# A change to a kernel

A Trainium2 kernel in raw Bass. Each change is traced through the code before it is run; then its result is given, and at the end why.

## The inputs

From the reference program:

~~~python
kernel_name = 'mk_flamingo_gated_d1_seqx_r4_3bbf6c'
~~~

The reference program's inputs, by name, type and shape:

~~~text
x: float32 [16, 256, 256]
ctx_1024: float32 [16, 256, 256]
g_xattn: float32 [1]
g_ffn: float32 [1]
L0_xattn_Wq: float32 [256, 256]
L0_xattn_bq: float32 [256]
L0_xattn_Wk: float32 [256, 256]
L0_xattn_bk: float32 [256]
L0_xattn_Wv: float32 [256, 256]
L0_xattn_bv: float32 [256]
L0_xattn_Wo: float32 [256, 256]
L0_xattn_bo: float32 [256]
L0_ffn_w_router: float32 [256, 8]
L0_ffn_w1: float32 [8, 256, 512]
L0_ffn_w3: float32 [8, 256, 512]
L0_ffn_w2: float32 [8, 512, 256]
L0_ffn_ws1: float32 [256, 512]
L0_ffn_ws3: float32 [256, 512]
L0_ffn_ws2: float32 [512, 256]
~~~

## The kernel

This version passes the check below. Parts that the changes do not touch are left out, as marked.

~~~python
from contextlib import ExitStack
import numpy as np
import concourse.bass as bass
from concourse import mybir
F32 = mybir.dt.float32
F32R = mybir.dt.float32r
I32 = mybir.dt.int32
U32 = mybir.dt.uint32
ALU = mybir.AluOpType
ACT = mybir.ActivationFunctionType
AX = mybir.AxisListType.X
P = 128
NB, L, E = 16, 256, 256
H, D = 16, 16
NX, HID = 8, 512
TC = L // P
EC = E // P
FC = HID // P
NTOK = NB * L
R = 3
RV = 4
RX = 7
RC = 2
AHEAD = 4
W_ORDER = (1, 0, 2, 3)
# ... lines 26 to 31 stand in the diff
TR = 256
TS = TR // P
REG = NTOK + 2 * TR
NT = (2 * NTOK) // TR + 2 * NX
NR = NT + 1
assert NT - (2 * NTOK) // TR == NB
MIX_FROM = 2
# ... lines 39 to 42 left out
WSZ = 2 * EC * HID + FC * E
W3O, W2O = EC * HID, 2 * EC * HID
NST = NTOK // P
NS = NTOK // TR
XW = E + 1
# ... lines 48 to 53 left out
C_MH = C_TI + NR
C_PAD = C_MH + 1
C_T2 = C_PAD + 1
C_T3 = C_T2 + NST
CW = C_T3 + NST
# ... lines 59 to 76 left out
def moved(e, sem, value):
    if isinstance(value, int) and value <= 0:
        return
    e.wait_ge(sem, value)
class Batch:
    def __init__(self, b):
        self.b = b
        self.slot = b % R
        self.turn = b // R
        self.v_slot = b % RV
        self.x_slot = b % RX
        self.c_slot = b % RC
    def n(self, per=1, k=0):
        return self.b * per + k
def build(nc, x, ctxT, gates, wT, bqk, bv, bo, wr, wall, cst, out):
    with ExitStack() as keep:
        def sem(name):
# ... lines 94 to 100 stand in the diff
        x2_d = nc.dram_tensor("x2_d", (NB, P, TC * E), F32, kind="Internal").ap()
        K = sb(keep, "consts", [P, CW])
        ident = K[:, C_ID:C_ID + P]
        gt = sb(keep, "gates_sb", [P, 2])
        gate = sb(keep, "gate_tanh", [P, 2])
# ... lines 106 to 110 left out
        tab = sb(keep, "table", [1, TW], I32)
        spare_v = sb(keep, "spare_v", [P, 1])
        spare_p = sb(keep, "spare_p", [P, 2])
        zero = sb(keep, "zero_rows", [P, XW])
        wts = sb(keep, "router_wts", [P, NST, 2])
        with ExitStack() as a:
            wt_h = sb(a, "wt_h", [P, 3, EC, E], F32R)
            wt_l = sb(a, "wt_l", [P, 3, EC, E], F32R)
            bqk_s = sb(a, "bqk_s", [P, 4])
            bv_s = sb(a, "bv_s", [P, EC, P])
            c_s = sb(a, "c_s", [P, EC, L])
            xn_s = sb(a, "xn_s", [P, TC, E])
            xnT_h = sb(a, "xnT_h", [P, EC, L], F32R)
            xnT_l = sb(a, "xnT_l", [P, EC, L], F32R)
            c_h = [sb(a, f"c_h{i}", [P, EC, L], F32R) for i in range(RC)]
            c_l = [sb(a, f"c_l{i}", [P, EC, L], F32R) for i in range(RC)]
            qk_s = sb(a, "qk_s", [P, 8, L], F32R)
            q4 = [sb(a, f"q4_{i}", [P, H // 2, L], F32R) for i in range(R)]
            k4 = [sb(a, f"k4_{i}", [P, H // 2, L], F32R) for i in range(R)]
            x_s = [sb(a, f"x_{i}", [P, TC, E]) for i in range(RX)]
            v_s = [sb(a, f"v_{i}", [P, TC, H, PVW]) for i in range(RV)]
# ... lines 132 to 138 left out
            gbo = sb(a, "gated_bo", [P, E])
# ... lines 140 to 144 left out
            wt_raw = pT[:, 0:4, :]
# ... lines 146 to 163 left out
            slot = sb(a, "slot_f", [P, TC, 2])
            slot_i = [sb(a, f"slot_i{i}", [P, TC, 2], I32) for i in range(2)]
        with ExitStack() as m:
# ... lines 167 to 188 left out
            o_o = [sb(m, f"oo_{i}", [P, TS, E]) for i in range(2)]
# ... lines 190 to 199 left out
        SS = keep.enter_context(nc.psum_tensor("bank_ss", [P, 1024], F32))
        SM = keep.enter_context(nc.psum_tensor("bank_sm", [P, 1024], F32))
        bank = [SS[:, 0:512], SS[:, 512:1024], SM[:, 0:512], SM[:, 512:1024]]
# ... lines 203 to 221 stand in the diff
        oq_ps = sem("oq_ps"); o_ok = sem("o_ok"); oT_ps = sem("oT_ps"); oTh_ok = sem("oTh_ok")
        oTl_ok = sem("oTl_ok"); op_ps = sem("op_ps"); xb_ok = sem("xb_ok")
        x2_ok = sem("x2_ok"); xn2_ok = sem("xn2_ok"); x2_st = sem("x2_st"); xT_st = sem("xT_st")
        xn2T_ps = sem("xn2T_ps"); xn2T_ok = sem("xn2T_ok"); lg_ps = sem("lg_ps"); lgc_ok = sem("lgc_ok"); pos_ok = sem("pos_ok"); lgd_ok = sem("lgd_ok")
        ex_ok = sem("ex_ok"); oh_ok = sem("oh_ok"); rk_ps = sem("rk_ps"); slot_ok = sem("slot_ok")
        sc_done = [sem(f"sc_done{k}") for k in range(2)]; acc_ok = sem("acc_ok")
        chain = sem("chain")
        cnt_ps = sem("cnt_ps"); tab_ok = sem("tab_ok"); ends_ok = sem("ends_ok"); z_first = sem("z_first"); z_done = sem("z_done"); z_pool = sem("z_pool");
        w_in = [sem(f"w_in{i}") for i in range(WP)]; w_used = sem("w_used"); w_ok = sem("w_ok")
        xg_in = sem("xg_in"); xs_in = [sem(f"xs_in{i}") for i in range(2)]; xt_ps = sem("xt_ps"); xh_ok = sem("xh_ok"); xl_ok = sem("xl_ok")
        h1_ps = sem("h1_ps"); h3_ps = sem("h3_ps"); sg_ok = sem("sg_ok"); g_ok = sem("g_ok")
        gh_ok = sem("gh_ok"); gl_ok = sem("gl_ok"); w2_ps = sem("w2_ps")
        y_ok = sem("y_ok"); y_st = sem("y_st"); to_in = sem("to_in"); go_ok = sem("go_ok"); tok_ok = sem("tok_ok"); x2_in = sem("x2_in")
        yg_in = [sem(f"yg_in{i}") for i in range(NB)]
        spare_ok = sem("spare_ok"); mix_ok = sem("mix_ok"); o_st = [sem(f"o_st{i}") for i in range(2)]
        block = keep.enter_context(nc.Block())
        def iterations(e, one):
            for i in range(-AHEAD, NB):
                one(i)
        def among_first(batch, n):
# ... lines 242 to 247 stand in the diff
            return (S, PAIRS - LATE + p) if p < LATE else (C, p - LATE)
        def parts(rows_d, first, n):
            return rows_d[bass.ds(first, n), :].rearrange("(t p) d -> p t d", p=P)
        def clear_behind(e, lists, done):
            for k in lists:
                z = e.value_load(tab[0:1, T_Z + k:T_Z + k + 1], min_val=0, max_val=NX * REG - 2 * TR)
                e.dma_start(xs_d[bass.ds(z, 2 * TR), :].rearrange("(t p) d -> p t d", p=P),
                            zero[:, :].unsqueeze(1).to_broadcast([P, 2 * TS, XW])).then_inc(done, 16)
        def mixed_at(j):
            first = max(0, 2 * (j - EARLY - MIX_FROM))
            return range(first, min(NB - 1, first + 2) if EARLY + MIX_FROM <= j < NB else first) if j < NB else range(NB - 1, NB)
        def part(i):
            return slice(i * WSZ // WP, (i + 1) * WSZ // WP)
        def stage(i, ahead):
            return Batch(i + ahead) if 0 <= i + ahead < NB else None
        @block.sync
        def _(sp):
            def load_x(n):
# ... lines 266 to 304 stand in the diff
                    sp.wait_ge(mT_ok, C.n(1, 1))
# ... lines 306 to 335 stand in the diff
            def load_shared(j, done=None):
                moved(sp, xl_ok, j - 1 if done is None else done)
                sp.wait_ge(xT_st, min(NB, j + 1) * 16)
# ... lines 339 to 347 left out
            store_turned(Batch(NB - 3))
            load_shared(2)
            store_x2(Batch(NB - 2))
# ... lines 351 to 375 left out
            def load_rows(u):
                r = tile_row(u)
                moved(sp, y_st, u * 32)
                sp.dma_start(to[:, :].unsqueeze(2), parts(xs_d, r, TR)[:, :, E:XW].bitcast(I32), allow_slow_non_contiguous=True).then_inc(to_in, 16)
# ... lines 380 to 404 left out
        def _(pe):
            def three(out, lhs, rhs, n, first=True, last=True):
                r = None
                for k in range(n):
                    (ah, al), (bh, bl) = lhs(k), rhs(k)
                    pe.matmul(out, ah, bh, start=first and k == 0, stop=False)
# ... lines 411 to 418 stand in the diff
            def transpose_x(g):
                pe.wait_ge(xg_in, g * 16 + 16)
                pe.wait_ge(xl_ok, g)
                for t in range(TS):
                    for k in range(EC):
                        r = pe.transpose(psX[:, k * TR + t * P:k * TR + (t + 1) * P], xg[:, t, k * P:(k + 1) * P], ident)
                r.then_inc(xt_ps, 1)
            def half_up(p, ps, off, done):
                for f in range(FC):
                    def weights(k):
                        at = slice(off + k * HID + f * P, off + k * HID + (f + 1) * P)
                        return w_h[p][:, at], w_l[p][:, at]
                    r = three(ps[f // 2][:, f % 2 * TR:(f % 2 + 1) * TR], weights,
                              lambda k: (xg_h[:, k, :], xg_l[:, k, :]), EC)
                r.then_inc(done, 1)
# ... lines 434 to 440 left out
            def down(g, p):
                pe.wait_ge(gl_ok, g + 1)
                pe.wait_ge(y_ok, g + 1)
                for t in range(TS):
                    r = three(psY[:, t * E:(t + 1) * E], lambda k: (gT_h[:, k, t * P:(t + 1) * P], gT_l[:, k, t * P:(t + 1) * P]),
                              lambda k: (w_h[p][:, W2O + k * E:W2O + (k + 1) * E],
                                         w_l[p][:, W2O + k * E:W2O + (k + 1) * E]), FC)
                r.then_inc(w2_ps, 1)
            def scores_to_exp(V, pv):
                if pv == 0:
                    pe.wait_ge(mrow, V.n(32, 32))
                moved(pe, exp_ok, V.n(PAIRS, pv - (V.b * PAIRS + pv > (NB - 1) * PAIRS - 2)))
                for half in range(TC):
                    for par in range(2):
                        own = slice(ROWS * par, ROWS * par + ROWS)
                        r = pe.matmul(exp_bank(V.b, pv)[:, par * 512 + half * L:par * 512 + (half + 1) * L],
                                      k4[V.slot][own, pv, half * P:(half + 1) * P], q4[V.slot][own, pv, :],
                                      start=True, stop=True)
# ... lines 459 to 469 stand in the diff
                r.then_inc(sm_ps, 1)
            def values(V, g):
# ... lines 472 to 478 stand in the diff
                    for i in range(4):
                        h = 4 * g + i
                        r = pe.matmul(OT[g % 2][PVW * i:PVW * (i + 1), :], v_s[V.v_slot][:, kc, h, :],
                                      pT[:, h % 8, kc * L:(kc + 1) * L], start=kc == 0, stop=kc == TC - 1)
                r.then_inc(pv_ps, 1)
            def transposes(bnk, src, done):
                for ic in range(EC):
                    for t in range(TC):
                        r = pe.transpose(bnk[:, ic * L + t * P:ic * L + (t + 1) * P],
                                         src[:, t, ic * P:(ic + 1) * P], ident)
                r.then_inc(done, 1)
# ... lines 490 to 495 left out
            def project(bnk, w, oc, src_h, src_l, done):
                three(bnk[:, oc * L:(oc + 1) * L],
                      lambda k: (wt_h[:, w, k, oc * P:(oc + 1) * P], wt_l[:, w, k, oc * P:(oc + 1) * P]),
                      lambda k: (src_h[:, k, :], src_l[:, k, :]), EC).then_inc(done, 1)
            def project_rows(bnk, t, src_h, src_l, high, rest, done):
                three(bnk[:, t * E:(t + 1) * E],
                      lambda k: (src_h[:, k, t * P:(t + 1) * P], src_l[:, k, t * P:(t + 1) * P]),
                      lambda k: (high[:, k, :], rest[:, k, :]), EC).then_inc(done, 1)
            def turn_max(C, S2):
# ... lines 505 to 509 left out
                for qc in range(TC):
                    r = pe.transpose(mT_p[:, qc * P:(qc + 1) * P], mx[C.slot][:, qc, :], ident)
                r.then_inc(mT_ps, 1)
            def turn_out(S):
                pe.wait_ge(o_ok, S.n(1, 1))
                transposes(T0, o_s, oT_ps)
            def project_out(S2):
                weights(S2, 3)
                pe.wait_ge(oTl_ok, S2.n(1, 1))
                for t in range(TC):
                    project_rows(T1, t, oT_h, oT_l, wo_h, wo_l, op_ps)
            def turn_norm(S2):
                pe.wait_ge(xn2_ok, S2.n(1, 1))
                pe.wait_ge(x2_ok, S2.n(1, 1))
# ... lines 524 to 530 stand in the diff
                        r = pe.matmul(lg_p[:, t * NX:(t + 1) * NX], xn2T[:, k, t * P:(t + 1) * P],
                                      wr_s[:, k, :], start=k == 0, stop=k == EC - 1)
                r.then_inc(lg_ps, 1)
            def rank(S3, at):
                pe.wait_ge(oh_ok, S3.n(1, 1))
                moved(pe, acc_ok, S3.n())
                ones, upper = K[:, C_ONE:C_ONE + P], K[:, C_UP:C_UP + P]
# ... lines 538 to 540 left out
            def one(i):
                A, B, C, S, S2, S3 = (stage(i, k) for k in (3, 1, 0, -1, -2, -3))
                for p in range(PAIRS):
                    V, pv = late_pair(C, S, p)
                    if V:
                        scores_to_exp(V, pv)
                    if B:
                        scores_to_max(B, p)
                    if p == 0 and C and not among_first(C, 1):
                        turn_max(C, S2)
                    if p == 0 and S:
                        values(S, 2)
                    if p == 1 and S3:
# ... lines 554 to 560 stand in the diff
                    if p == 2 and S:
                        values(S, 3)
                    if p == 2 and A:
                        pe.wait_ge(xn_ok, A.n(1, 1))
                        if C:
                            pe.wait_ge(mT_ok, C.n(1, 1))
                        if S2:
# ... lines 568 to 574 stand in the diff
                        project_out(S2)
                    if p == 3 and S3:
                        if A:
                            pe.wait_ge(kh_ok, A.n(1, 1))
                        else:
                            pe.wait_ge(vr_ok, NB)
# ... lines 581 to 583 left out
                    if p == 5 and S:
# ... lines 585 to 590 left out
                        if among_first(S, 1):
                            pe.wait_ge(gbo_ok, 1)
                        if C:
                            pe.wait_ge(mT_ok, C.n(1, 1))
# ... lines 595 to 620 stand in the diff
                            pe.wait_ge(o_ok, S.n(1, 1))
                        turn_norm(S2)
                if B and among_first(B, 1):
                    turn_max(B, None)
            iterations(pe, one)
            x13, x14, x15 = (Batch(NB - k) for k in (3, 2, 1))
# ... lines 627 to 649 left out
            pe.wait_ge(vr_ok, NB)
# ... lines 651 to 659 left out
            pe.matmul(T0[:, 0:NX], K[:, C_ONE:C_ONE + P], acc[:, 0, :], start=True, stop=True).then_inc(cnt_ps, 1)
# ... lines 661 to 674 left out
            def expert(k, p, before, tb, ends):
                pe.wait_ge(w_ok, k * WP + 2 * WP)
                tile(tb, p, before)
                te = ends if isinstance(ends, list) else [value(T_E, k + i, EARLY + 2, EARLY + NT) for i in range(ends)]
# ... lines 679 to 689 left out
            with pe.Fori(end + 1, end + (NB - EARLY)) as g:
                tile(g, SHARED, SHARED, routed=False)
            down(end + (NB - 1 - EARLY), SHARED)
# ... lines 693 to 707 stand in the diff
                    act.wait_ge(bo_ps, 1)
                act.wait_ge(ss_ps, V.n(PAIRS, pv + 1))
                moved(act, pv_ps, V.n(4, pv // 2 - 1))
                act.activation(pT[:, 2 * (pv % 4):2 * (pv % 4) + 2, :].rearrange("p h t -> p (h t)"),
                               exp_bank(V.b, pv)[:, :], ACT.Exp, scale=D ** -0.5).then_inc(exp_ok, 1)
            def head_out(V, g):
                if V:
                    act.wait_ge(pv_ps, V.n(4, g + 1))
                    moved(act, oq_ps, V.n(2, -2))
                    act.activation(oT_s[V.b % 2][:, g, :], OT[g % 2], ACT.Copy).then_inc(ot_ok, 1)
            def from_bank(dst, bnk, ps, b, used, count, done):
                act.wait_ge(ps, b.n(1, 1))
                moved(act, used, count)
                act.activation(dst[:, :, :], bnk[:, :].rearrange("p (c t) -> p c t", c=EC), ACT.Copy).then_inc(done, 1)
            def out_high(S):
                from_bank(oT_h, T0, oT_ps, S, op_ps, S.n(2), oTh_ok)
            def norm_out(S3):
                moved(act, xT_st, S3.n(16))
                from_bank(xn2T, T1, xn2T_ps, S3, lg_ps, S3.n(), xn2T_ok)
            def router_exp(S3):
                act.wait_ge(lgd_ok, S3.n(1, 1))
# ... lines 729 to 749 stand in the diff
                        moved(act, mrow, C.n(32))
                        act.activation(mT[:, :], mT_p, ACT.Copy, scale=-1.0).then_inc(mT_ok, 1)
                    if p == 1:
                        head_out(S, 2)
                    if p == 2 and A:
                        q_or_k(1, T2, k_ps, 0)
                    if p == 3:
                        head_out(S, 3)
                    if p == 3 and A:
                        from_bank(xnT_h, T0, xnT_ps, A, q_ps, A.n(2), xnTh_ok)
# ... lines 760 to 766 stand in the diff
                        out_high(S)
                def behind(p):
                    if p == 0 and S3:
                        norm_out(S3)
# ... lines 771 to 783 stand in the diff
                        act.activation(w_h0[:, part(n)], wraw[:, part(n)], ACT.Copy).then_inc(w_used, 1)
                    if i == NB - 1 and p == 1:
                        x_high_shared(0, 0)
                for p in range(PAIRS):
                    before(p)
                    V, pv = late_pair(C, S, p)
# ... lines 790 to 797 stand in the diff
                act.activation(xg_h[:, :, :], xsT[j % 2][:, :, :], ACT.Copy).then_inc(xh_ok, 1)
            def x_high_routed(g):
                act.wait_ge(xt_ps, g + 1)
                act.wait_ge(h3_ps, g)
                act.activation(xg_h[:, :, :], psX[:, :].rearrange("p (c t) -> p c t", c=EC), ACT.Copy).then_inc(xh_ok, 1)
# ... lines 803 to 808 left out
            def g_high(g):
                act.wait_ge(g_ok, g + 1)
                moved(act, w2_ps, g)
                act.activation(gT_h[:, :, :], gg[:, :, :], ACT.Copy).then_inc(gh_ok, 1)
            def y_early(g):
                act.wait_ge(w2_ps, g + 1)
                act.activation(ysh[:, g, :], psY[:, :], ACT.Copy).then_inc(y_ok, 1)
            def y_before(g, sent):
                act.wait_ge(w2_ps, g)
                moved(act, y_st, sent * 32)
                act.activation(y_s[:, :, :].rearrange("p t d -> p (t d)"), psY[:, :], ACT.Copy).then_inc(y_ok, 1)
# ... lines 820 to 880 left out
        def _(v):
            seen = {"k": 0}
            def mark(ins):
                seen["k"] += 1
                ins.then_inc(chain, 1)
# ... lines 886 to 889 left out
            def link(ins):
                mark(ins)
                settle()
# ... lines 893 to 907 stand in the diff
            def scale_gates():
                v.wait_ge(gate_ok, 1)
                link(v.tensor_scalar(gsc[:, 0:1], gate[:, 1:2], 1.0 / 3.0, None, ALU.mult))
# ... lines 911 to 921 stand in the diff
                for t in range(TC):
                    r = v.bn_stats(st[:, t, :], src[:, t, :])
                mark(r)
            def mean_and_variance(st, mv):
                settle(apart=True)
                for t in range(TC):
                    r = v.bn_aggr(mv[:, t, :], st[:, t, :])
                mark(r)
            def add_eps(mv, done):
                settle()
                v.tensor_scalar(mv[:, :, 1], mv[:, :, 1], 1e-5, None, ALU.add).then_inc(done, 1)
            def row_max(B, p):
                v.wait_ge(sm_ps, B.n(PAIRS, p + 1))
                if p == 0:
                    moved(v, mT_ps, B.n(1, 1 - R))
                v.tensor_reduce(mx[B.slot][:, :, :].rearrange("p t (r q) -> p r t q", r=2)[:, :, :, p],
                                max_bank(B.b, p)[:, :].rearrange("p (r t k) -> p r t k", r=2, t=TC), AX, ALU.max).then_inc(mx_ok, 1)
            def best_two(S3):
# ... lines 940 to 947 left out
                v.tensor_tensor(lgd[S3.slot][:, :, :], m8[:, :, :], m8[:, :, 0:1].to_broadcast([P, TC, NX]), ALU.subtract).then_inc(lgd_ok, 1)
            def masks(S3):
# ... lines 950 to 954 left out
                v.tensor_tensor(acc[:, 1, :], acc[:, 0, :], msk[:, 0, :], ALU.add).then_inc(oh_ok, 1)
            def positions(S3, at):
                v.wait_ge(rk_ps, S3.n(1, 1))
                v.tensor_tensor(pos[:, :, :], at.rearrange("p (t e) -> p t e", t=TC),
                                K[:, C_EB:C_EB + NX].unsqueeze(1).to_broadcast([P, TC, NX]), ALU.add).then_inc(pos_ok, 1)
                v.wait_ge(pos_ok, S3.n(1, 1))
                mark(v.tensor_tensor(pr[:, :, :, :], oh[:, :, :, :], pos[:, :, :].unsqueeze(2).to_broadcast([P, TC, 2, NX]), ALU.mult))
            def list_slots(S3):
# ... lines 963 to 965 left out
                v.tensor_copy(slot_i[S3.b % 2][:, :, :], slot[:, :, :]).then_inc(slot_ok, 1)
                v.tensor_tensor(acc[:, 0, :], acc[:, 1, :], msk[:, 1, :], ALU.add).then_inc(acc_ok, 1)
# ... lines 968 to 975 left out
            def residual(S2):
# ... lines 977 to 979 left out
                v.scalar_tensor_tensor(x2_s[:, :, :], T1[:, :].rearrange("p (t d) -> p t d", t=TC), gate[:, 0:1],
                                       x_s[S2.x_slot][:, :, :], ALU.mult, ALU.add).then_inc(x2_ok, 1)
# ... lines 982 to 1004 left out
            def out_low(S):
                v.wait_ge(oTh_ok, S.n(1, 1))
                low(oT_l[:, :, :], bank_chunks(T0), oT_h[:, :, :]).then_inc(oTl_ok, 1)
            def one(i):
                Eb, A, B, S, S2, S3, S4 = (stage(i, k) for k in (4, 3, 1, -1, -2, -3, -4))
# ... lines 1010 to 1020 left out
                def behind(p):
                    if p == 0 and Eb:
                        v.wait_ge(x_in[Eb.b % 2], 16 * (Eb.b // 2) + 16)
# ... lines 1024 to 1035 left out
                    if p == 3 and A:
                        v.wait_ge(xnTh_ok, A.n(1, 1))
                        low(xnT_l[:, :, :], bank_chunks(T0), xnT_h[:, :, :]).then_inc(xnTl_ok, 1)
# ... lines 1039 to 1048 left out
                    if i == NB - 1 and p in (0, 1, 3):
                        n = (0, 1, None, 2)[p]
                        v.wait_ge(w_used, n + 1)
                        v.tensor_tensor(w_l0[:, part(n)], wraw[:, part(n)], w_h0[:, part(n)].bitcast(F32), ALU.subtract).then_inc(w_ok, 1)
                    if i == NB - 1 and p == 2:
                        x_low_shared(0, 0)
                for p in range(PAIRS):
                    before(p)
                    if B:
# ... lines 1058 to 1072 stand in the diff
            def x_low_routed(g):
                v.wait_ge(xh_ok, g + 1)
                low(xg_l[:, :, :], psX[:, :].rearrange("p (c t) -> p c t", c=EC), xg_h[:, :, :]).then_inc(xl_ok, 1)
# ... lines 1076 to 1173 left out
            def add_late(j):
                v.wait_ge(w2_ps, end + (j + 1 - EARLY))
                v.scalar_tensor_tensor(x2a[:, j, :], psY[:, :], gsc[:, 0:1], x2a[:, j, :], ALU.mult, ALU.add).then_inc(y_ok, 1)
# ... lines 1177 to 1212 left out
        def _(po):
# ... lines 1214 to 1216 left out
            def cut(k, p, tiles=None, which=range(WP)):
                for i in which:
# ... lines 1219 to 1223 left out
                    po.tensor_tensor(w_l[p][:, part(i)], wraw[:, part(i)], w_h[p][:, part(i)].bitcast(F32), ALU.subtract).then_inc(w_ok, 1)
                    if k < NX:
                        load_w(k + 1, i)
            def carry(n):
                po.wait_ge(spare_ok, n + 1)
# ... lines 1229 to 1236 stand in the diff
                if among_first(S2, 1):
                    po.wait_ge(gbo_ok, 1)
                xr = x_s[S2.x_slot]
                po.tensor_tensor(xr[:, :, :], xr[:, :, :], gbo[:, :].unsqueeze(1).to_broadcast([P, TC, E]), ALU.add).then_inc(xb_ok, 1)
            def scatter(S3, k):
# ... lines 1242 to 1246 left out
                own = (C_T2, C_T3)[k] + S3.n(TC)
                po.tensor_copy(xn2_s[S3.slot][:, :, E].bitcast(I32), K[:, own:own + TC]).then_inc(tok_ok, 1)
                po.wait_ge(tok_ok, S3.n(2, k + 1))
                carry(S3.n(2, k))
                for t in range(TC):
                    po.indirect_dma_start(
                        out=xs_d, out_offset=bass.IndirectOffsetOnAxis(ap=slot_i[S3.b % 2][:, t, k:k + 1].bitcast(U32), axis=0),
                        in_=xn2_s[S3.slot][:, t, :], in_offset=None).then_inc(sc_done[k], 16)
            def one(i):
                Eb, A, S2, S3, S4 = (stage(i, k) for k in (4, 3, -2, -3, -4))
                def leave_low(side, high_ok, done):
                    po.wait_ge(high_ok, A.n(1, 1))
                    high, rest = (qk_s[:, 4 * side + 2 * half:4 * side + 2 * half + 2, :] for half in range(2))
                    po.tensor_tensor(rest, rest.bitcast(F32), high.bitcast(F32), ALU.subtract).then_inc(done, 1)
                if S2:
                    add_bias(S2)
                if A:
# ... lines 1264 to 1269 stand in the diff
                    po.tensor_tensor(xn_s[:, :, :], x_s[Eb.x_slot][:, :, :], bmv[:, :, 0:1].to_broadcast([P, TC, E]), ALU.subtract).then_inc(xc_ok, 1)
# ... lines 1271 to 1283 stand in the diff
                        load_w(1, n)
                if S4:
                    scatter(S4, 1)
                if i == NB - 1:
                    scatter(S3, 0)
                if Eb and Eb.b == NB // 2:
# ... lines 1290 to 1292 left out
            x13, x14, x15 = (Batch(NB - k) for k in (3, 2, 1))
            scatter(Batch(NB - 4), 1)
# ... lines 1295 to 1319 left out
            def scatter_y(g):
# ... lines 1321 to 1323 left out
                po.tensor_tensor(go[:, 1:2], go[:, 0:1], go[:, 0:1], ALU.add).then_inc(go_ok, 1)
# ... lines 1325 to 1344 left out
            po.tensor_tensor(go[:, 1:2], go[:, 0:1], go[:, 0:1], ALU.add).then_inc(go_ok, 1)
            for b in range(NB):
                po.dma_start(yg[:, b], yd[2 * TR * b:2 * TR * (b + 1), :].rearrange("(t p k) d -> p t k d", t=TS, k=2)).then_inc(yg_in[b], 16)
def kernel(**inputs):
# ... lines 1349 to 1356 left out
    def rows(v):
        return _np.broadcast_to(v[None, :], (P_, v.shape[0]))
    wT = _np.stack([chunks(a["L0_xattn_" + n].T) for n in ("Wq", "Wk", "Wv", "Wo")])
# ... lines 1360 to 1381 left out
~~~

## The check

Each version is built for the chip and then run in the instruction-level simulator with its race detector on. The run must end, and the outputs must be finite and agree with the reference within bounds. A version can fail by a data race, a semaphore race, a deadlock, NaN or inf, wrong values, a read of memory that it has not written, or a refusal by the build. The simulator fills memory that was never written with NaN and refuses most reads of bytes that still belong to an earlier tile.

## Change 1, to the kernel above

~~~diff
--- before.py
+++ after.py
@@ -26,6 +26,7 @@
 PAIRS = H // 2
 LATE = 2
 ROWS = 64
+GAP = ROWS // D
 MROW = ROWS - 1
 WP = 3
 PVW = 32
@@ -94,7 +95,7 @@
             return keep.enter_context(nc.semaphore(name))
         def sb(stack, name, shape, dt=F32):
             return stack.enter_context(nc.sbuf_tensor(name, shape, dt))
-        qk_d = nc.dram_tensor("qk_d", (R, 2, EC, P, 3, L), F32, kind="Internal").ap()
+        qk_d = nc.dram_tensor("qk_d", (R, 8, P, L), F32, kind="Internal").ap()
         xs_d = nc.dram_tensor("xs_d", (NX * REG, XW), F32, kind="Internal").ap()
         yd = nc.dram_tensor("y_d", (2 * NTOK + P, E), F32, kind="Internal").ap()
         xT_d = nc.dram_tensor("xT_d", (NB, P, EC * L), F32, kind="Internal").ap()
@@ -203,19 +204,20 @@
         bank += [keep.enter_context(nc.psum_tensor(f"bank{i}", [P, 512], F32)) for i in range(4, 8)]
         T2, T0, T1 = bank[5], bank[6], bank[7]
         OT = [bank[4][:, 0:L], bank[4][:, L:2 * L]]
+        V_RAMP, Q_RAMP = bank[4], T1
         mT_p, lg_p, rk_p = T0[0:H, 0:L], T1[:, 0:TC * NX], T2[:, 0:TC * NX]
         rk_tail = bank[4][:, 0:TC * NX]
         psX, psY, psH1, psH3 = bank[4], bank[5], bank[2:4], bank[0:2]
-        k_in = sem("k_in"); wt_in = [sem(f"wt_in{w}") for w in range(4)]; wth_ok = sem("wth_ok"); wtl_ok = sem("wtl_ok"); few_in = sem("few_in")
+        k_in = sem("k_in"); wt_in = [sem(f"wt_in{w}") for w in range(4)]; wth_ok = sem("wth_ok"); wtl_ok = sem("wtl_ok"); few_in = sem("few_in"); bqk_in = sem("bqk_in")
         zero_ok = sem("zero_ok"); q_zero = sem("q_zero"); k_init = sem("k_init"); v_init = sem("v_init"); gate_ok = sem("gate_ok"); bo_ps = sem("bo_ps"); gbo_ok = sem("gbo_ok")
         x_in = [sem(f"x_in{i}") for i in range(2)]; c_in = sem("c_in")
         var1_ok = sem("var1_ok"); rstd1_ok = sem("rstd1_ok"); var2_ok = sem("var2_ok"); rstd2_ok = sem("rstd2_ok")
         xn_ok = sem("xn_ok"); xc_ok = sem("xc_ok"); xnT_ps = sem("xnT_ps"); xnTh_ok = sem("xnTh_ok"); xnTl_ok = sem("xnTl_ok")
         ch_ok = sem("ch_ok"); cl_ok = sem("cl_ok")
-        q_ps = sem("q_ps"); qh_ok = sem("qh_ok"); ql_ok = sem("ql_ok")
-        k_ps = sem("k_ps"); kh_ok = sem("kh_ok"); kl_ok = sem("kl_ok")
+        q_ps = sem("q_ps"); qH_ok = sem("q_high_ok"); qh_ok = sem("qh_ok"); ql_ok = sem("ql_ok")
+        k_ps = sem("k_ps"); kH_ok = sem("k_high_ok"); kh_ok = sem("kh_ok"); kl_ok = sem("kl_ok")
         v_ps = sem("v_ps"); vr_ok = sem("vr_ok");
-        qk_st = [sem(f"qk_st{side}") for side in "qk"]; stk = [sem(f"stk{i}") for i in range(R)]
+        high_st = [sem(f"{side}_high_st") for side in "qk"]; low_st = [sem(f"{side}_low_st") for side in "qk"]; stk = [sem(f"stk{i}") for i in range(R)]
         sm_ps = sem("sm_ps"); mx_ok = sem("mx_ok"); mT_ps = sem("mT_ps"); mT_ok = sem("mT_ok")
         mrow = sem("mrow")
         ss_ps = sem("ss_ps"); exp_ok = sem("exp_ok"); pv_ps = sem("pv_ps"); ot_ok = sem("ot_ok")
@@ -242,6 +244,8 @@
             return batch.b < n
         def exp_bank(b, pv):
             return SM if b == NB - 1 and pv % 2 or b == NB - 2 and pv == PAIRS - 1 else SS
+        def q_bank(A):
+            return Q_RAMP if among_first(A, R) else T2
         def max_bank(b, p):
             return SS if b == 0 and p % 2 else SM
         def late_pair(C, S, p):
@@ -266,39 +270,42 @@
                 moved(sp, var1_ok, n.n(1, -1))
                 sp.dma_start(x_s[n.x_slot][:, :, :], x[bass.ds(n.b, 1)].rearrange("b (t p) d -> p (b t) d", p=P)).then_inc(x_in[n.b % 2], 16)
             def load_c(n):
+                moved(sp, ch_ok, n.n())
+                moved(sp, cl_ok, n.n())
                 sp.dma_start(c_s[:, :, :], ctxT[bass.ds(n.b, 1)].rearrange("b (c p) t -> p (b c) t", p=P)).then_inc(c_in, 16)
             sp.sem_inc(xg_in, EARLY * 16)
             sp.sem_inc(xt_ps, EARLY)
             sp.sem_inc(to_in, EARLY * 16)
+            def load_weights(w):
+                sp.dma_start(wt_raw[:, w, :], wT[w].rearrange("p c n -> p (c n)")).then_inc(wt_in[w], 16)
             load_x(Batch(0))
+            load_c(Batch(0))
+            load_weights(1)
             sp.dma_start(K[:, :], cst).then_inc(k_in, 16)
-            load_c(Batch(0))
-            for w in W_ORDER:
-                sp.dma_start(wt_raw[:, w, :], wT[w].rearrange("p c n -> p (c n)")).then_inc(wt_in[w], 16)
+            load_weights(0)
+            load_weights(2)
+            sp.dma_start(bqk_s[:, :], bqk).then_inc(bqk_in, 16)
+            load_x(Batch(1))
+            load_weights(3)
             sp.dma_start(gt[:, :], gates).then_inc(few_in, 16)
-            sp.dma_start(bqk_s[:, :], bqk).then_inc(few_in, 16)
             sp.dma_start(bv_s[:, :, :], bv).then_inc(few_in, 16)
             sp.dma_start(gbo[:, :], bo).then_inc(few_in, 16)
             sp.dma_start(wr_s[:, :, :], wr).then_inc(few_in, 16)
             def half_out(A, side):
-                if A.b > 0:
-                    sp.wait_ge(qk_st[side], A.n(48))
-                sp.wait_ge((qh_ok, kh_ok)[side], A.n(1, 1))
-                for term in (1 - side, 2 - side):
-                    sp.dma_start(qk_d[A.slot, side, :, :, term, :].rearrange("c p t -> p c t"),
-                                 qk_s[:, 4 * side:4 * side + 2, :].bitcast(F32)).then_inc(qk_st[side], 16)
-                sp.wait_ge((ql_ok, kl_ok)[side], A.n(1, 1))
-                sp.dma_start(qk_d[A.slot, side, :, :, 2 * side, :].rearrange("c p t -> p c t"),
-                             qk_s[:, 4 * side + 2:4 * side + 4, :].bitcast(F32)).then_inc(qk_st[side], 16)
+                for high, done, st in ((0, (qH_ok, kH_ok)[side], high_st[side]), (2, (ql_ok, kl_ok)[side], low_st[side])):
+                    moved(sp, st, A.n(16))
+                    sp.wait_ge(done, A.n(1, 1))
+                    c8 = 4 * side + high
+                    sp.dma_start(qk_d[A.slot, c8:c8 + 2].rearrange("c p t -> p c t"), qk_s[:, c8:c8 + 2, :].bitcast(F32)).then_inc(st, 16)
             def terms_in(F, side):
-                sp.wait_ge(qk_st[side], F.n(48, 48))
                 if among_first(F, R):
                     sp.wait_ge((q_zero, k_init)[side], F.b + 1)
-                for par in range(2):
-                    rows = qk_d[F.slot, side].rearrange("c p n t -> (c p) n t").rearrange("(s q d) n t -> q d n s t", q=2, d=D)[par]
-                    rows = rows.rearrange("d n s t -> (d n) s t")
-                    dst = (q4, k4)[side][F.slot][ROWS * par:ROWS * par + 3 * D, :, :]
-                    sp.dma_start(dst.bitcast(F32), rows).then_inc(stk[F.slot], 16)
+                for st, terms, c8 in ((high_st[side], ((1, 2), (0, 1))[side], 4 * side), (low_st[side], ((0,), (2,))[side], 4 * side + 2)):
+                    sp.wait_ge(st, F.n(16, 16))
+                    rows = qk_d[F.slot, c8:c8 + 2].rearrange("c p t -> (c p) t").rearrange("(s j) t -> j s t", j=2 * D)
+                    for term in terms:
+                        dst = (q4, k4)[side][F.slot][term:P:GAP, :, :]
+                        sp.dma_start(dst.bitcast(F32), rows).then_inc(stk[F.slot], 16)
             def one(i):
                 X, Eb, A, F, C, S2, S3 = (stage(i, k) for k in (5, 4, 3, 2, 0, -2, -3))
                 if C:
@@ -306,30 +313,33 @@
                     for par in range(2):
                         row = ROWS * par + MROW
                         sp.dma_start(q4[C.slot][row:row + 1, :, :].bitcast(F32), mT[8 * par:8 * par + 8, :].bitcast(F32)).then_inc(mrow, 16)
-                if X and among_first(X, RX):
+                if X and 1 < X.b < RX:
                     load_x(X)
-                if Eb:
-                    moved(sp, ch_ok, Eb.n())
-                    moved(sp, cl_ok, Eb.n())
-                    if not among_first(Eb, 1):
-                        load_c(Eb)
+                if Eb and Eb.b > R:
+                    load_c(Eb)
+                if i == -AHEAD:
+                    load_c(X)
                 if S3:
                     store_turned(S3)
                 if F:
                     moved(sp, ss_ps, F.n(PAIRS, -(R - 1) * PAIRS))
                     if not among_first(F, R):
                         terms_in(F, 1)
-                    terms_in(F, 0)
+                        terms_in(F, 0)
                 if A:
                     half_out(A, 1)
                     if among_first(A, R):
                         terms_in(A, 1)
+                if A and among_first(A, R - 1):
+                    load_c(X)
                 if S2:
                     store_x2(S2)
                 if X and not among_first(X, RX):
                     load_x(X)
                 if A:
                     half_out(A, 0)
+                    if among_first(A, R):
+                        terms_in(A, 0)
                 if i == NB - 2:
                     load_shared(0)
                     load_shared(1)
@@ -411,8 +421,6 @@
                     pe.matmul(out, al, bh, start=False, stop=False)
                     r = pe.matmul(out, ah, bl, start=False, stop=last and k == n - 1)
                 return r
-            pe.wait_ge(k_in, 16)
-            pe.wait_ge(zero_ok, 1)
             def weights(batch, w):
                 if among_first(batch, 1):
                     pe.wait_ge(wtl_ok, W_ORDER.index(w) + 1)
@@ -459,11 +467,11 @@
                 r.then_inc(ss_ps, 1)
             def scores_to_max(B, p):
                 if p == 0:
-                    pe.wait_ge(stk[B.slot], B.turn * 64 + 64)
+                    pe.wait_ge(stk[B.slot], B.turn * 96 + 96)
                 moved(pe, mx_ok, B.n(PAIRS, p - among_first(B, 1)))
                 for half in range(TC):
                     for par in range(2):
-                        own = slice(ROWS * par, ROWS * par + 3 * D)
+                        own = slice(ROWS * par, ROWS * par + MROW)
                         r = pe.matmul(max_bank(B.b, p)[:, par * 512 + half * L:par * 512 + (half + 1) * L],
                                       q4[B.slot][own, p, half * P:(half + 1) * P], k4[B.slot][own, p, :],
                                       start=True, stop=True)
@@ -472,7 +480,7 @@
                 if g == 0:
                     if among_first(V, RV):
                         pe.wait_ge(v_init, V.b + 1)
-                    pe.wait_ge(vr_ok, V.n(1, 1))
+                    pe.wait_ge(vr_ok, max(R, V.n(1, 1)))
                 pe.wait_ge(exp_ok, V.n(PAIRS, 2 * g + 2))
                 moved(pe, ot_ok, V.n(4, g))
                 for kc in range(TC):
@@ -524,7 +532,7 @@
                 transposes(T1, xn2_s[S2.slot][:, :, 0:E], xn2T_ps)
             def logits(S3):
                 if among_first(S3, 1):
-                    pe.wait_ge(few_in, 80)
+                    pe.wait_ge(few_in, 64)
                 pe.wait_ge(xn2T_ok, S3.n(1, 1))
                 for t in range(TC):
                     for k in range(EC):
@@ -554,7 +562,10 @@
                         logits(S3)
                     if p == 1 and A:
                         pe.wait_ge(cl_ok, A.n(1, 1))
-                        moved(pe, vr_ok, A.n())
+                        if among_first(A, R):
+                            moved(pe, kh_ok, A.n())
+                        else:
+                            pe.wait_ge(vr_ok, A.n())
                         weights(A, 1)
                         for oc in range(EC):
                             project(T2, 1, oc, c_h[A.c_slot], c_l[A.c_slot], k_ps)
@@ -568,7 +579,16 @@
                             pe.wait_ge(oTl_ok, S2.n(1, 1))
                         else:
                             moved(pe, xnTl_ok, A.n())
+                        if A.b == 0:
+                            pe.wait_ge(k_in, 16)
+                        if A.b == 2:
+                            pe.wait_ge(gbo_ok, 1)
                         transposes(T0, xn_s, xnT_ps)
+                    if p == 3 and A and among_first(A, R):
+                        weights(A, 2)
+                        moved(pe, vr_ok, A.n())
+                        for t in range(TC):
+                            project_rows(V_RAMP, t, c_h[A.c_slot], c_l[A.c_slot], wt_h[:, 2], wt_l[:, 2], v_ps)
                     if p == 3 and S2:
                         if S3:
                             pe.wait_ge(lgc_ok, S3.n(1, 1))
@@ -595,26 +615,28 @@
                         attention_rows(S)
                     if p == 5 and A:
                         pe.wait_ge(xnTl_ok, A.n(1, 1))
-                        pe.wait_ge(kh_ok, A.n(1, 1))
+                        if among_first(A, R):
+                            moved(pe, qh_ok, A.n())
+                        else:
+                            pe.wait_ge(kh_ok, A.n(1, 1))
                         if S3:
                             pe.wait_ge(pos_ok, S3.n(1, 1))
                         weights(A, 0)
                         for oc in range(EC):
-                            project(T2, 0, oc, xnT_h, xnT_l, q_ps)
+                            project(q_bank(A), 0, oc, xnT_h, xnT_l, q_ps)
                     if p == 6 and C:
                         values(C, 1)
                     if p == 6 and S:
                         turn_out(S)
-                    if p == 7 and A:
-                        weights(A, 2)
+                    if p == 7 and A and not among_first(A, R):
                         pe.wait_ge(qh_ok, A.n(1, 1))
                         for t in range(TC):
                             project_rows(T2, t, c_h[A.c_slot], c_l[A.c_slot], wt_h[:, 2], wt_l[:, 2], v_ps)
                     if p == 7 and A and A.b == 1:
-                        pe.wait_ge(few_in, 80)
+                        pe.wait_ge(few_in, 64)
                         pe.wait_ge(wt_in[3], 16)
                         for k in range(EC):
-                            r = pe.matmul(T1[:, 0:E], bv_s[:, k, :], wt_raw[:, 3, k * E:(k + 1) * E], start=k == 0, stop=k == EC - 1)
+                            r = pe.matmul(T0[:, 0:E], bv_s[:, k, :], wt_raw[:, 3, k * E:(k + 1) * E], start=k == 0, stop=k == EC - 1)
                         r.then_inc(bo_ps, 1)
                     if p == 7 and S2:
                         if S:
@@ -693,15 +715,16 @@
         @block.scalar
         def _(act):
             act.sem_inc(y_ok, 1)
-            def clear_q(i):
-                act.activation(q4[i][:, :, :], zero[:, 0:E].unsqueeze(1).to_broadcast([P, H // 2, L]), ACT.Copy).then_inc(q_zero, 1)
-            act.wait_ge(zero_ok, 1)
-            clear_q(0)
-            for w in W_ORDER:
+            def high_weights(w):
                 act.wait_ge(wt_in[w], 16)
                 act.activation(wt_h[:, w, :, :] if w < 3 else wo_h[:, :, :], wt_raw[:, w, :].rearrange("p (c n) -> p c n", c=EC), ACT.Copy).then_inc(wth_ok, 1)
-            act.wait_ge(few_in, 80)
-            act.activation(gate[:, :], gt[:, :], ACT.Tanh).then_inc(gate_ok, 1)
+            def high_context(Eb):
+                act.wait_ge(c_in, Eb.n(16, 16))
+                moved(act, v_ps, Eb.n(2, -2 * (RC - 1)))
+                act.activation(c_h[Eb.c_slot][:, :, :], c_s[:, :, :], ACT.Copy).then_inc(ch_ok, 1)
+            high_context(Batch(0))
+            for w in W_ORDER:
+                high_weights(w)
             def probs(V, pv):
                 if pv == 0 and among_first(V, 1):
                     act.wait_ge(wtl_ok, 4)
@@ -729,21 +752,24 @@
                 act.activation(ex[S3.slot][:, :, :], lgd[S3.slot][:, :, :], ACT.Exp).then_inc(ex_ok, 1)
             def one(i):
                 Eb, A, F, C, S, S3 = (stage(i, k) for k in (4, 3, 2, 0, -1, -3))
-                def q_or_k(side, bnk, ps, oc):
-                    if oc == 0:
+                def q_or_k(side, bnk, ps, half):
+                    if half == 0:
                         act.wait_ge(ps, A.n(2, 2))
-                        moved(act, qk_st[side], A.n(48))
-                    for half in range(2):
+                        if A.b == 0:
+                            act.wait_ge(bqk_in, 16)
+                        moved(act, high_st[side], A.n(16))
+                    else:
+                        moved(act, low_st[side], A.n(16))
+                    for oc in range(EC):
                         dst = qk_s[:, 4 * side + 2 * half + oc, :]
                         r = act.activation(dst.bitcast(F32) if half else dst, bnk[:, oc * L:(oc + 1) * L], ACT.Identity,
                                            bias=bqk_s[:, 2 * side + oc:2 * side + oc + 1])
-                    if oc == EC - 1:
-                        r.then_inc((qh_ok, kh_ok)[side], 1)
+                    r.then_inc(((qH_ok, qh_ok), (kH_ok, kh_ok))[side][half], 1)
                 def before(p):
                     if p == 0 and F:
                         act.wait_ge(v_ps, F.n(2, 2))
                         moved(act, pv_ps, F.n(4, -4 * (RV - 1)))
-                        act.activation(v_s[F.v_slot][:, :, :, 0:D], T2[:, :].rearrange("p (t h d) -> p t h d", t=TC, h=H),
+                        act.activation(v_s[F.v_slot][:, :, :, 0:D], (V_RAMP if among_first(F, R) else T2)[:, :].rearrange("p (t h d) -> p t h d", t=TC, h=H),
                                        ACT.Copy).then_inc(vr_ok, 1)
                     if p == 0 and C:
                         act.wait_ge(mT_ps, C.n(1, 1))
@@ -760,7 +786,7 @@
                     if p == 5:
                         head_out(C, 0)
                     if p == 6 and A:
-                        q_or_k(0, T2, q_ps, 0)
+                        q_or_k(0, q_bank(A), q_ps, 0)
                     if p == 7:
                         head_out(C, 1)
                     if p == 7 and S:
@@ -771,13 +797,12 @@
                     if p == 2 and A:
                         q_or_k(1, T2, k_ps, 1)
                     if p == 4 and Eb:
-                        act.wait_ge(c_in, Eb.n(16, 16))
-                        moved(act, v_ps, Eb.n(2, -2 * (RC - 1)))
-                        act.activation(c_h[Eb.c_slot][:, :, :], c_s[:, :, :], ACT.Copy).then_inc(ch_ok, 1)
+                        if Eb.b > 0:
+                            high_context(Eb)
                     if p == 4 and S3:
                         router_exp(S3)
                     if p == 6 and A:
-                        q_or_k(0, T2, q_ps, 1)
+                        q_or_k(0, q_bank(A), q_ps, 1)
                     if i == SPLIT_AT and p in (1, 3, 5):
                         n = p // 2
                         act.wait_ge(w_in[n], 16)
@@ -790,8 +815,9 @@
                     if V:
                         probs(V, pv)
                     behind(p)
-                if Eb and among_first(Eb, R - 1):
-                    clear_q(Eb.b + 1)
+                if A and among_first(A, 1):
+                    act.wait_ge(few_in, 64)
+                    act.activation(gate[:, :], gt[:, :], ACT.Tanh).then_inc(gate_ok, 1)
             def x_high_shared(j, g):
                 act.wait_ge(xs_in[j % 2], 16 * (j // 2) + 16)
                 moved(act, h3_ps, g)
@@ -893,15 +919,15 @@
             v.memset(zero[:, :], 0.0)
             link(v.memset(acc[:, :, :], 0.0))
             v.tensor_copy(spare_v[:, :], acc[:, 0, 0:1]).then_inc(zero_ok, 1)
-            v.wait_ge(k_in, 16)
-            mark(v.tensor_copy(zero[:, E:E + 1].bitcast(I32), K[:, C_PAD:C_PAD + 1]))
+            def clear_q(i):
+                v.tensor_copy(q4[i][:, :, :], zero[:, 0:1].unsqueeze(2).to_broadcast([P, H // 2, L])).then_inc(q_zero, 1)
             def clear_k(i):
                 v.tensor_copy(k4[i][:, :, :], K[:, C_MROW:C_MROW + 1].unsqueeze(2).to_broadcast([P, H // 2, L])).then_inc(k_init, 1)
             def clear_v(i):
                 v.memset(v_s[i][:, :, :, D:D + 1], 1.0)
                 v.memset(v_s[i][:, :, :, D + 1:PVW], 0.0).then_inc(v_init, 1)
-            def weights_low():
-                for n, w in enumerate(W_ORDER):
+            def weights_low(first, count):
+                for n, w in list(enumerate(W_ORDER))[first:first + count]:
                     v.wait_ge(wth_ok, n + 1)
                     rest, high = (wt_l[:, w], wt_h[:, w]) if w < 3 else (wo_l[:, :, :], wo_h[:, :, :])
                     v.tensor_tensor(rest, wt_raw[:, w, :].rearrange("p (c n) -> p c n", c=EC), high.bitcast(F32), ALU.subtract).then_inc(wtl_ok, 1)
@@ -911,11 +937,14 @@
                 link(v.tensor_scalar(gsc[:, 1:2], gate[:, 1:2], 2.0 / 3.0, None, ALU.mult))
             def out_bias():
                 v.wait_ge(bo_ps, 1)
-                v.wait_ge(few_in, 80)
-                link(v.tensor_tensor(gbo[:, :], T1[:, 0:E], gbo[:, :], ALU.add))
+                v.wait_ge(few_in, 64)
+                link(v.tensor_tensor(gbo[:, :], T0[:, 0:E], gbo[:, :], ALU.add))
                 v.tensor_scalar(gbo[:, :], gbo[:, :], gate[:, 0:1], None, ALU.mult).then_inc(gbo_ok, 1)
             def bank_chunks(bnk):
                 return bnk[:, :].rearrange("p (c t) -> p c t", c=EC)
+            v.wait_ge(zero_ok, 1)
+            clear_q(0)
+            clear_v(0)
             def low(dst, ps, high):
                 return v.tensor_tensor(dst, ps, high.bitcast(F32), ALU.subtract)
             def stats(src, st):
@@ -1058,15 +1087,22 @@
                         row_max(B, p)
                     behind(p)
                 if Eb and Eb.b == 0:
-                    weights_low()
-                if Eb and among_first(Eb, R):
-                    clear_k(Eb.b)
-                if Eb and Eb.b == 0:
+                    weights_low(0, 3)
+                    v.wait_ge(k_in, 16)
+                    clear_k(0)
+                if A and A.b == 0:
+                    weights_low(3, 1)
+                if A and among_first(A, R - 1):
+                    clear_q(A.b + 1)
+                    clear_k(A.b + 1)
+                    clear_v(A.b + 1)
+                if A and A.b == 0:
                     scale_gates()
-                if Eb and among_first(Eb, RV):
-                    clear_v(Eb.b)
+                    mark(v.tensor_copy(zero[:, E:E + 1].bitcast(I32), K[:, C_PAD:C_PAD + 1]))
                 if A and A.b == 1:
                     out_bias()
+                if A and A.b == R - 1:
+                    clear_v(R)
             def x_low_shared(j, g):
                 v.wait_ge(xh_ok, g + 1)
                 low(xg_l[:, :, :], xsT[j % 2][:, :, :], xg_h[:, :, :]).then_inc(xl_ok, 1)
@@ -1229,8 +1265,9 @@
                 po.tensor_tensor(spare_p[:, 1:2], spare_p[:, 0:1], spare_p[:, 0:1], ALU.add).then_inc(spare_ok, 1)
             po.memset(spare_p[:, :], 0.0).then_inc(spare_ok, 1)
             po.wait_ge(spare_ok, 1)
-            po.wait_ge(k_in, 16)
             def root(mv, rs, asked, b, done):
+                if b.b == 0:
+                    po.wait_ge(k_in, 16)
                 po.wait_ge(asked, b.n(1, 1))
                 po.tensor_tensor(rs[:, :], mv[:, :, 1], K[:, C_MH:C_MH + 1].to_broadcast([P, TC]), ALU.pow).then_inc(done, 1)
             def add_bias(S2):
@@ -1264,6 +1301,11 @@
                     leave_low(1, kh_ok, kl_ok)
                 if S4:
                     scatter(S4, 0)
+                def context_low():
+                    po.wait_ge(ch_ok, Eb.n(1, 1))
+                    po.tensor_tensor(c_l[Eb.c_slot][:, :, :], c_s[:, :, :], c_h[Eb.c_slot][:, :, :].bitcast(F32), ALU.subtract).then_inc(cl_ok, 1)
+                if Eb and among_first(Eb, R):
+                    context_low()
                 if Eb:
                     root(bmv, rstd, var1_ok, Eb, rstd1_ok)
                     moved(po, xnT_ps, Eb.n())
@@ -1271,13 +1313,11 @@
                     po.wait_ge(rstd1_ok, Eb.n(1, 1))
                     po.wait_ge(xc_ok, Eb.n(1, 1))
                     po.tensor_tensor(xn_s[:, :, :], xn_s[:, :, :], rstd[:, :].unsqueeze(2).to_broadcast([P, TC, E]), ALU.mult).then_inc(xn_ok, 1)
-                    if A and among_first(A, 1):
-                        leave_low(0, qh_ok, ql_ok)
-                    po.wait_ge(ch_ok, Eb.n(1, 1))
-                    po.tensor_tensor(c_l[Eb.c_slot][:, :, :], c_s[:, :, :], c_h[Eb.c_slot][:, :, :].bitcast(F32), ALU.subtract).then_inc(cl_ok, 1)
+                if Eb and not among_first(Eb, R):
+                    context_low()
                 if S2:
                     root(bmv2, rstd2, var2_ok, S2, rstd2_ok)
-                if A and not among_first(A, 1):
+                if A:
                     leave_low(0, qh_ok, ql_ok)
                 if i == NB - 1:
                     for n in range(WP):
~~~

### Trace

1. The diff, hunk by hunk.
- Constants: `GAP = 4`.
- `qk_d` becomes (R, 8, P, L).
- Names: `V_RAMP` = bank 4, `Q_RAMP` = T1. New semaphores are `bqk_in`, `qH_ok`, `kH_ok`, and `high_st`/`low_st`, which replace `qk_st`.
- Helper: `q_bank`.
- SP: load order, `few_in` total 64, `half_out`, `terms_in`, `load_c` placement, and early `terms_in(A, 0)`.
- PE: start waits moved, `stk` step 96, max rows 0..62, `vr_ok` floor R, K and V waits, V into bank 4 at p 3, Q into T1, output-bias matmul into T0.
- ACT: first context and weights, `q_or_k` split by half, V source bank, gate moved.
- VectorE: clears moved, `weights_low` split, `out_bias` reads T0, pad column written later.
- GpSimd: `k_in` moved into `root`, `context_low` early for batches 0..2, `leave_low(0)` always last.

2. Layout. `"(s j) t -> j s t", j=2 * D` gives DRAM row 32s+j, so s is the pair and j = 16q+d. The destination `[term:P:GAP]` has 32 partitions, 4j+term = 64q+4d+term. Both sides are [32, 8, 256]. The partition step is in dim 0, so the Trainium skill's DMA warning about later dims that step partitions does not apply. Q holds low, high, high and K holds high, high, low, giving the same three products as before. Rows 4d+3 of q4 stay zero, except 63 and 127, which carry the max. `own` for max stops at 62, so row 63 is not read there.

3. Stack counts. Each side posts two high copies and one low copy, 48. Two sides make 96 per turn, matching `B.turn * 96 + 96`. Batches 0..2 are stacked in the A position and batch 3 first at i=1 as F, so none is stacked twice. Does `qk_d` slot 0 get rewritten at i=0 (A=3) while batch 0 is being read? SP waited `mT_ok` for C=0 there, and that follows the PE's `stk` wait.

4. Start of the ramp. `clear_k(0)` ends VectorE's i=-4 and `terms_in(0,1)` comes at i=-3. `clear_q/k/v(1)` end i=-3, and batch 2's end i=-2. SP waits are `q_zero`, `k_init` ≥ b+1, which are reached. Contexts: batch 0 at start, 1 at i=-4, 2 at i=-3, 3 at i=-2, 4 at i=0. Each load waits `ch_ok` and `cl_ok` for all earlier batches. At i=-3 these are 2 and 2, reached by `high_context(1)` and `context_low` without needing SP further on. No cycle appears.

5. Banks. V in bank 4: PE waits `vr_ok` ≥ b before reuse, and `values` waits `max(R, ...)` = 3 before OT overwrites it. Q in T1: the next Q write waits `qh_ok` ≥ b, and PE's first other write there, `attention_rows` at i=1, stands behind its wait for `vr_ok` ≥ 3. Bias matmul in T0 at i=-2, p 7: PE passed `xnTl_ok` ≥ 2 at p 5. The next T0 write (A=2) waits `gbo_ok`. At A=3 T2 is taken after `vr_ok` ≥ 3, which ACT posts after its batch 2 K reads.

6. Moved input waits. `ident` is first used behind `k_in` at A=0. ACT waits `bqk_in` before its first bias. GpSimd waits `k_in` in `root` for batch 0. `few_in` has four loads, 64. `clear_q(0)` reads zero column 0 behind `zero_ok`. Readers of the pad column lie partly in left-out lines, which cannot be judged.

7. Reuse of `qk_s`. The old ACT code waited `qk_st` ≥ 48·b, which included the low store and therefore GpSimd's finished subtraction. The new half 0 waits only `moved(act, high_st[side], A.n(16))`. The high store waits only `qH_ok`/`kH_ok`. Yet `leave_low` reads the high half: `tensor_tensor(rest, rest.bitcast(F32), high.bitcast(F32), ALU.subtract)`. Can ACT overwrite the high half of the next batch before that read has finished?

8. K side. ACT's write for A follows `k_ps`, and PE waited `cl_ok` ≥ b+1. The GpSimd instruction behind that, `context_low` for this batch, stands after `leave_low(1)` of batch b-1 in the same iteration. Each core takes its own partitions in order, so completion of the later instruction on all cores covers the earlier one. K is ordered.

9. Q side, middle trip, A=5, i=2. ACT at p 4 waits `c_in` for batch 6. SP issued that load at i=2, after `half_out(4, 0)` of i=1, which waited `ql_ok` ≥ 5. So the read is finished before ACT's p 6 write. A=3 at i=0 is the same, through load 4.

10. Q side, ramp, A=1, i=-2. The GpSimd order at i=-3 is `leave_low(1)` for 0, `context_low` for 1, `root`, `xn_ok` for 1, then `leave_low(0)` for 0. Which wait before ACT's p 6 write reaches that last instruction?
- `c_in` for batch 2 at p 4: SP issued it at i=-3 before `half_out(0, 0)`, waiting `cl_ok` ≥ 2, which is earlier on GpSimd.
- `high_st[0]` ≥ 16: needs `qH_ok` only.
- `low_st[1]` ≥ 16: K's low store, earlier on SP.
- `q_ps`: PE waited `xnTl_ok` (from `xn_ok` 2, earlier on GpSimd), `qh_ok` ≥ 1 (ACT's own), `cl_ok` ≥ 2, `kh_ok` ≥ 1 and `vr_ok` ≥ 1.
None reaches `ql_ok` 1. `low_st[0]` ≥ 16 is waited only in half 1, after the two high writes of half 0. The x load issued after `half_out(0,0)` is batch 3's, which VectorE needs only at i=-1.

11. A=2 at i=-1 repeats it. Load 3 was issued at i=-2 before `half_out(1, 0)`, and `cl_ok` 3 and `xn_ok` 3 both precede `leave_low(0)` for batch 1. Some VectorE lines before p 3 are left out. A wait there on the Q remainder would be needed to close the gap, and none is printed. In time the read probably finishes long before, so values would likely stay right, but nothing orders the two.

12. Weighing. Layout, counts, banks and start-up waits hold. The one open place is ACT's write of `qk_s[:, 0:2]` for batches 1 and 2 against GpSimd's read of the same bytes for batches 0 and 1. It is a write after an unordered read, made by splitting `qk_st` and by loading contexts early. The race detector is expected to report it. The remaining doubt is the left-out VectorE lines.

Verdict before the run: it fails with a data race (chance of passing: 30 in 100).

### Result

The version failed with a data race.

~~~text
RaceCondition: Single-core race (core 0)
WRITE(qk_s) without proper synchronization with prior op READ(qk_s) which is Pool instruction #16, but this WRITE is only synchronized with Pool instructions through #15.
Prior Instruction I-9321 :  PL TensorTensor wait:S[qh_ok]>=1 out=[dt.float32r@qk_s_set+512:[[2048, 128], [1, 512]]] in=[dt.float32@qk_s_set+512:[[2048, 128], [1, 512]], dt.float32@qk_s_set:[[2048, 128], [1, 512]]] op=AluOpType.subtract  update:S[ql_ok]++1
Current Instruction I-6105 : ACT Activation wait:S[q_high_st]>=16 out=[dt.float32r@qk_s_set:[[2048, 128], [1, 256]]] in=[dt.float32@bank7_set:[[512, 128], [1, 256]], dt.float32@bqk_s_set:[[4, 128], [1, 1]], 1, 0] func=ActivationFunctionType.Identity 
~~~

## Trying a fix

Step 10 found it. Pool instruction #16, `I-9321`, is `leave_low(0)` of batch 0, reading `qk_s` from offset 0. `I-6105` is the half 0, `oc` 0 write of batch 1; `S[q_high_st]>=16` is its wait. A repair must order ACT's write behind that read, as a wait on `ql_ok` would, also for batch 2 of step 11.

~~~diff
--- before.py
+++ after.py
@@ -759,4 +759,5 @@
                             act.wait_ge(bqk_in, 16)
                         moved(act, high_st[side], A.n(16))
+                        moved(act, (ql_ok, kl_ok)[side], A.n())
                     else:
                         moved(act, low_st[side], A.n(16))
~~~

Before batch b overwrites the high half, ACT now waits for b finished subtractions, on either side. The old `qk_st` wait implied these counts, and GpSimd reaches `leave_low(0)` of batch b-1 without needing ACT's next q write, so no cycle appears. The next increment follows `qh_ok` or `kh_ok` of batch b, hence the wait. The split itself stays. What remains is a fault hidden behind this one, likely around the pad column or in left-out lines. Chance of passing: 80 in 100.

The patched version passed the check.

The patched version passed, so the run confirms the order that the added line supplies; it was not run on a chip. The patch cures the fault and keeps the split. It gives up only the overlap of ACT's high write with the unfinished subtraction. The `kl_ok` half repeats an order that step 8 found in place, and no run tested either half alone. The check reported no further fault, so the fault that the try expected around the pad column or in left-out lines did not appear.

## Why change 1 failed

The rule, from the code and the message: of other engines' compute, a store's completion counter covers only what its queue had waited for by the time that store was issued. The old `qk_st` ≥ 48·b included the low store, which SP issued behind `ql_ok` or `kl_ok`, and so GpSimd's read of the high half as well.

On a chip the engines run in parallel and synchronise only through semaphores, and the Trainium skill's architecture page calls unsynchronised access a real hazard. A late GpSimd read would subtract batch 1's high half from batch 0's value. How often that happens was not run.

The trace in hindsight. Step 10 decided it, with step 7 for what opened the gap; both hold. Step 1's "always last" is loose: in later iterations `scatter(S4, 1)` still follows `leave_low(0)`, which does not matter for batches 0 and 1. Recounted: A=5 at i=2 is covered through load 6 behind `ql_ok` ≥ 5; 48 per side makes 96. The gap at A=2 in step 11 was never reported by a run of its own, and the added line closes it as well. That step's doubt about left-out VectorE lines is settled for A=1 only. Its remark that values would likely stay right is a guess. The pass of the patched version supports the layout, count and bank findings of steps 2 to 6.

To carry over. When one completion counter is split so that a writer waits only for part of the stores, list every reader of the reused bytes, including a compute engine deriving the second part from the first. Then find the wait that reaches each reader for the first few batches, where earlier prefetching may remove an indirect order that later batches keep.
